# A change to a kernel

A Trainium2 kernel in raw Bass. Each change is traced through the code before it is run; then its result is given, and at the end why.

## The inputs

The reference program's inputs, by name, type and shape:

~~~text
x: float32 [4096, 256]
adj: int32 [4096, 4096]
L0_gnn_W_self: float32 [256, 256]
L0_gnn_b_self: float32 [256]
L0_gnn_W_nb: float32 [256, 256]
L0_gnn_b_nb: float32 [256]
L0_gnn_W_comb: float32 [512, 256]
L0_gnn_b_comb: float32 [256]
L0_ffn_Wg: float32 [256, 8]
L0_ffn_bg: float32 [8]
L0_ffn_W1: float32 [8, 256, 256]
L0_ffn_b1: float32 [8, 256]
L0_ffn_W2: float32 [8, 256, 256]
L0_ffn_b2: float32 [8, 256]
~~~

## The kernel

This version passes the check below. Parts that the changes do not touch are left out, as marked.

~~~python
import math
from contextlib import ExitStack
import concourse.bass as bass
from concourse import mybir
ALU = mybir.AluOpType
ACT = mybir.ActivationFunctionType
AX = mybir.AxisListType
F32 = mybir.dt.float32
F16 = mybir.dt.float16
F8 = mybir.dt.float8e4
BF16 = mybir.dt.bfloat16
I32 = mybir.dt.int32
U32 = mybir.dt.uint32
P = 128
Q = 32
G = P // Q
EPS = 1e-5
XS = 2.0 ** 11
def gnn_moe_kernel(nc, x, adj, W_self, b_self, W_nb, b_nb, W_comb, b_comb, Wg, bg, W1, b1, W2, b2, out):
    N, D = x.shape
    E, _, H = W1.shape
    NT = N // P
    B = 4
    NG = NT // B
    KT = D // P
    NQ = N // G
    TT = 2 * P
    CAP = N + TT
    ET = (2 * N + E * (TT - 1)) // TT
    EA = -(-(N - E * (TT - 1)) // TT)
    EB = ET - EA
    DUM = ET - 2 * N // TT
    ROWS = E * CAP + DUM * TT
    RW = D + 4
    TOK, EXP0, W0, DW = D, D + 1, D + 2, D + 3
    SEG = NG // 2 + 1
    RUNS = SEG * E
    def done_by(k):
        return (2 * B * P * (max(k, NG // 2 - 1) + 1) + E * (TT - 1)) // TT
    assert D == H == 2 * P and N % (G * P) == 0 and E == 8 and B == 4
    xs_dram = nc.dram_tensor("dispatched", (ROWS, RW), F32, kind="Internal").ap()
    yp_dram = nc.dram_tensor("pair_out", (2 * N, D), F32, kind="Internal").ap()
    x_v = x.rearrange("(g k c e) d -> g k c (e d)", g=G, k=NG, c=Q, e=B)
    out_v = out.rearrange("(g k c e) d -> g k c (e d)", g=G, k=NG, c=Q, e=B)
    adj_q = adj.rearrange("n (g j) -> (n g) j", g=G)
    adj_v = adj.rearrange("(b k r e) (g j) -> k e g r b j", b=G, k=NG, r=Q, e=B, g=G)
    yp_v = yp_dram[0:2 * N, :].rearrange("(k p e) d -> k p (e d)", k=NG, p=P, e=2 * B)
    with ExitStack() as ctx:
        def sb(name, shape, dt):
            return ctx.enter_context(nc.sbuf_tensor(name, shape, dt))
        def sem(name):
            return ctx.enter_context(nc.semaphore(name))
        bank = [ctx.enter_context(nc.psum_tensor(f"bank{i}", [P, 512], F32)) for i in range(8)]
# ... lines 54 to 63 left out
        emr, fms = bank[7][:, 2 * B * E:2 * B * E + 3], bank[6][:, 0:3]
        x_sb = sb("x_sb", [P, NT, D], F32)
        rows = sb("rows", [P, NT * RW], F32)
        row16 = rows[:, :].bitcast(F16).rearrange("p (t d) -> p t d", t=NT)
# ... lines 68 to 89 left out
        region = sb("region", [P, 1, E + 1], F32)
        carry = sb("carry", [P, NG], F32)
        st6 = sb("st6", [P, B, 6], F32)
        ve = sb("ve", [P, NT], F32)
# ... lines 94 to 134 left out
        NQT = N // TT
# ... lines 136 to 148 left out
        RY = 8
# ... lines 150 to 158 left out
        def cut_setup(n):
            cuts[0] += n
            assert cuts[0] <= 2 * E * KT * H
            return setup_mem[:, cuts[0] - n:cuts[0]]
# ... lines 163 to 172 left out
        def cut(n):
            cuts[1] += n
            assert cuts[1] <= 8 * NQ
            return ring[:, cuts[1] - n:cuts[1]]
        R = 8
# ... lines 178 to 183 left out
        ysb = rows_f[:, 0:2 * RY, 0:D].rearrange("p (a s) n -> p a s n", s=2)
        yin = [m.bitcast(F32).rearrange("p (a e k n) -> p a e k n", a=2, e=B, k=2)[:, a] for m in
               (z_lo[:, :, :].rearrange("p t n -> p (t n)"), maskT[:, :, :].rearrange("p a n -> p (a n)")) for a in range(2)]
        Y = len(yin)
        late = z_lo[:, :, :].rearrange("p t n -> p (t n)").bitcast(F32)
        taken = [0]
        def cut_late(n):
            taken[0] += n
            assert taken[0] <= NT * D // 2
            return late[:, taken[0] - n:taken[0]]
# ... lines 194 to 203 left out
        etp16 = [b_[:, :].bitcast(F16) for b_ in tps]
        mask32 = [mask[:, i].rearrange("p b j -> p (b j)").bitcast(U32).rearrange("p (b k w) -> p b k w", b=G, k=NG) for i in range(2)]
        maskT32 = [maskT[:, i].bitcast(U32).rearrange("p (k b w) -> p b k w", b=G, k=NG) for i in range(4)]
        maskT8 = [maskT[:, i].rearrange("p (k m e) -> p k m e", k=NG, e=B) for i in range(4)]
        s_w, s_small, s_b12 = sem("weights_loaded"), sem("small_loaded"), sem("expert_biases_loaded")
        s_x = [sem("x0_loaded"), sem("x1_loaded"), sem("x2_loaded"), sem("x4_loaded"), sem("x6_loaded")]
        s_iot, s_b2 = sem("table_iotas"), sem("b2_loaded")
        s_io, s_cst, s_idt, s_pad = sem("iotas"), sem("constants"), sem("identity"), sem("pad_rows")
        s_wtp, s_wtc, s_fold, s_wfh, s_scw = (sem(n) for n in (
            "weights_transposed", "wT_copied", "weights_folded", "fold_hi", "fold_scales"))
        s_gi = sem("gather_indices")
        s_fmx, s_fmr, s_fch, s_wf, s_bb, s_cp, s_cb = (sem(n) for n in (
            "fold_max", "fold_max_sums", "fold_chain", "fold_split", "bias_spread", "const_product", "const_row"))
        s_st, s_ve, s_rs, s_nb = sem("stats_chain"), sem("variance"), sem("rstd"), sem("norm_scales")
        s_xh, s_hiA, s_hiD, s_loD, s_loP = (sem(n) for n in (
            "normalised", "hi_by_scalar", "hi_by_vector", "lo_by_vector", "lo_by_pool"))
        s_agh, s_agl, s_atp, s_aev, s_zp = (sem(n) for n in (
            "agg_hi", "agg_lo", "agg_and_self_transposed", "agg_and_self_copied", "combined_product"))
        s_adj = [sem(f"adj_loaded{i}") for i in range(4)]
        s_mD, s_mA, s_T, s_mm = sem("mask_by_vector"), sem("mask_by_scalar"), sem("mask_transposed"), sem("neighbours_summed")
        s_dg, s_ts, s_x1, s_s2, s_ve2, s_rs2 = (sem(n) for n in (
            "degree_chain", "acc_read", "x1_made", "stats2_chain", "variance2", "rstd2"))
        s_xh2, s_hi2, s_lo2, s_tp2, s_xT2, s_lgp = (sem(n) for n in (
            "normalised2", "hi2", "lo2", "transposed2", "transposed2_copied", "logits_product"))
        s_lg = sem("logits")
        s_rc, s_both, s_sl, s_rkp, s_slot = (sem(n) for n in ("route_chain", "one_hots", "slot_chain", "ranks", "slots"))
        s_sc = [sem("first_half_dispatched"), sem("second_half_dispatched")]
        s_ew, s_emx, s_emr, s_ech, s_es, s_eh, s_el = (sem(n) for n in (
            "expert_weights_loaded", "expert_max", "expert_max_sums", "expert_chain", "expert_scales",
            "expert_hi", "expert_lo"))
        s_tch, s_tab, s_dum = (sem(n) for n in ("table_chain", "tables", "dummies_written"))
        s_padw, s_gap, s_pow, s_eb = sem("pads_written"), sem("logit_gaps"), sem("gap_powers"), sem("power_base")
        s_er = [sem(f"expert_rows_loaded{i}") for i in range(R)]
        s_etp, s_idc, s_exT, s_ehp, s_eg, s_ehi, s_elo, s_eyp, s_ey = (sem(n) for n in (
            "e_transposed", "e_numbers_copied", "e_transposed_copied", "e_hidden_product", "e_hidden", "e_hidden_hi", "e_hidden_lo",
            "e_out_product", "e_out"))
        s_ysc = [sem(f"outputs_scattered{i}") for i in range(RY)]
        s_padr = sem("pad_places")
        s_g2, s_gt = sem("gate_steps"), sem("outputs_weighted")
        s_yl, s_o1, s_o2, s_out = [sem(f"pairs_loaded{i}") for i in range(Y)], sem("first_added"), sem("second_added"), sem("out_written")
        class Chain:
            def __init__(self, eng, s, base):
                self.eng, self.s, self.base, self.n = eng, s, base, 0
            def __call__(self, ins):
                self.n += 1
                ins.then_inc(self.s, 1)
                self.eng.wait_ge(self.s, self.base + self.n)
        def flat(a, t):
            return a[:, at(t), :].rearrange("p o n -> p (o n)")
        def spread(a, n=B):
            return a[:, :].rearrange("p (o e) -> p o e", o=1).to_broadcast((P, n, E))
        def at(t, n=1):
            return slice(t, t + n) if isinstance(t, int) else bass.ds(t, n)
        def div(t, u, known, lag, n):
            return (known - lag) // n if known is not None else (unroll[0] // n) * kreg[0] + (u - lag) // n
        kreg, unroll = [None], [B]
        AGG, EVAC, X1, NORM, LOGIT, SCORE, HOT, SLOT = 3, 4, 5, 6, 7, 8, 11, 13
        PA, PZ, PT, PL, PR = 1, 2, 4, 5, 10
        EMAX, ESCALE, ESPLIT, PM = 2, 3, 4, 1
        GATE_STEPS = NT + SLOT - B + 1
        def steps(eng, step, peel, end, total=None, tail=0):
            run(eng, step, None, end)
        def run(eng, step, loops, end, n=B, done=0):
            for t in range(done, end):
                step(t, t, t)
        LAST_RANKS, EARLY_PE, EARLY_DVE = NT + PR - B, 2, 1
        TAB1 = EA
        def live(known, lag, total=None):
            total = NT if total is None else total
            return known is None or 0 <= known - lag < total
        def write_pad(eng, e):
            row = eng.value_load(padrow[0:1, e:e + 1], min_val=0, max_val=ROWS - TT)
            eng.dma_start(xs_dram[bass.ds(row, TT), :].rearrange("(p s) n -> p s n", s=2),
                          pad[:, :, :].to_broadcast((P, 2, RW))).then_inc(s_padw, 16)
        HI_DVE, LO_DVE = 24, 24
        def z_row(t):
            return z_hi[:, at(t), 0:D].rearrange("p o d -> p (o d)")
        def hi_made(eng, t):
            if t < HI_DVE:
                eng.wait_ge(s_hiA, t + 1)
            else:
                eng.wait_ge(s_hiD, t - HI_DVE + 1)
        def lo_made(eng, t):
            if t < LO_DVE:
                eng.wait_ge(s_loP, t + 1)
            else:
                eng.wait_ge(s_loD, t - LO_DVE + 1)
        def load_experts(eng, held, lags, t, u, known):
            kept = {j: r for j, r in held.get("tiles", {}).items() if u > 0}
            held["tiles"] = {}
            for lag in lags:
                if live(known, lag, ET):
                    held[lag] = kept.get(u - lag)
                    if held[lag] is None:
                        held[lag] = eng.value_load(tab[0:1, 1, at(t - lag)], min_val=0, max_val=E - 1)
                    kept[u - lag] = held[lag]
            held["tiles"] = {j: r for j, r in kept.items() if j > u - max(lags)}
        XCUT = (0, 1, 2, 4, 6, NG)
        def load_x(eng, i, quadrants):
            a, b = XCUT[i:i + 2]
            for g in quadrants:
                eng.dma_start(x_sb[Q * g:Q * g + Q, B * a:B * b, :].rearrange("p (k e) d -> p k (e d)", e=B),
                              x_v[g, a:b].rearrange("k c n -> c k n")).then_inc(s_x[i], 16)
        def apart(eng):
            eng.nop(nofuse=True)
        block = ctx.enter_context(nc.Block())
        @block.sync
        def _(sp):
            for i in range(len(XCUT) - 1):
                load_x(sp, i, (0, 1))
            def load_adj(t):
                s = 2 * (t % 2)
                if t >= 2:
                    sp.wait_ge(s_mD, t - 1)
                for g in range(G):
                    sp.dma_start(stage[Q * g:Q * g + Q, s], adj_v[t // B, t % B, g, :, 0:2, :]).then_inc(s_adj[s], 16)
            def load_expert(k):
                if k:
                    sp.wait_ge(s_el, 2 * k)
                for w, m in enumerate((W1, W2)):
                    sp.dma_start(wst[:, w], m[k].rearrange("(t p) n -> p t n", p=P)).then_inc(s_ew, 16)
            def write_dummy(i):
                q = E * CAP + i * TT
                sp.dma_start(xs_dram[q:q + TT, :].rearrange("(p s) n -> p s n", s=2),
                             pad[:, :, :].to_broadcast((P, 2, RW))).then_inc(s_dum, 16)
            for t in range(NT):
                if t == 2:
                    for w, b_ in enumerate((b_self, b_nb)):
                        sp.dma_start(bcol[:, w, :], b_.rearrange("(t p) -> p t", p=P), allow_slow_non_contiguous=True).then_inc(s_small, 16)
                    sp.dma_start(wg_f[:, :, :], Wg.rearrange("(t p) n -> p t n", p=P)).then_inc(s_small, 16)
                    sp.dma_start(const_bc[:, :], b_comb.rearrange("(o n) -> o n", o=1).to_broadcast((P, D))).then_inc(s_small, 16)
                    sp.dma_start(bg_bc[:, :], bg.rearrange("(o n) -> o n", o=1).to_broadcast((P, E))).then_inc(s_small, 16)
                    load_expert(0)
                    sp.wait_ge(s_pad, 2)
                if t >= 7 and t % B == 3:
                    load_expert((t - 3) // B)
                load_adj(t)
# ... lines 341 to 345 left out
            def load_rows(t):
                if t == 0:
                    sp.wait_ge(s_sc[0], 16 * NT)
                if t == EA:
                    sp.wait_ge(s_padr, 1)
                    for e in range(E):
                        write_pad(sp, e)
                    sp.wait_ge(s_dum, 16 * DUM)
                    sp.wait_ge(s_padw, 16 * E)
                    sp.wait_ge(s_tab, 4)
                    sp.wait_ge(s_sc[1], 16 * NT)
                a = t % R
                if t >= R:
                    sp.wait_ge(s_etp, t - R + 1)
                    sp.wait_ge(s_idc, t - R + 1)
                    apart(sp)
                row = sp.value_load(tab[0:1, 0, at(t)], min_val=0, max_val=ROWS - TT)
                sp.dma_start(erow_f[:, a], xs_dram[bass.ds(row, TT), :].rearrange("(p s) n -> p s n", s=2)).then_inc(s_er[a], 16)
                if t == R - 1:
                    sp.wait_ge(s_mm, NT)
                    sp.dma_start(b2_bc[:, :, :].rearrange("p e n -> p (e n)"),
                                 b2.rearrange("(o e) n -> o (e n)", o=1).to_broadcast((P, E * H))).then_inc(s_b2, 16)
            def load_pairs(k):
                if k == 0 or done_by(k) > done_by(k - 1):
                    for a in range(RY):
                        sp.wait_ge(s_ysc[a], 32 * -(-(done_by(k) - a) // RY))
                if k >= Y:
                    sp.wait_ge(s_o2, k - Y + 1)
                sp.dma_start(yin[k % Y].rearrange("p e k n -> p (e k n)"), yp_v[k]).then_inc(s_yl[k % Y], 16)
            def write_out(k):
                sp.wait_ge(s_o2, k + 1)
                for g in range(G):
                    sp.dma_start(out_v[g, k], x_sb[Q * g:Q * g + Q, B * k:B * k + B, :].rearrange("p e d -> p (e d)")).then_inc(s_out, 16)
            for t in range(ET):
                load_rows(t)
                if t >= ET - Y:
                    load_pairs(t - ET + Y)
            for k in range(Y, NG):
                load_pairs(k)
                for done in {4: (0,), 5: (1, 2), 6: (3, 4, 5)}.get(k, ()):
                    write_out(done)
            for k in (NG - 2, NG - 1):
                write_out(k)
            sp.wait_ge(s_out, 16 * G * NG)
        @block.gpsimd
        def _(pool):
            gp = nc.gpsimd
            gp.iota(diff[:, :], [[1, P]], base=0, channel_multiplier=-1).then_inc(s_io, 1)
            gp.memset(mhalf[:, :], -0.5).then_inc(s_io, 1)
            small = dict(channel_multiplier=0, allow_small_or_imprecise_dtypes=True)
            gp.iota(iota8[:, :], [[1, E]], base=0, **small).then_inc(s_io, 1)
            gp.iota(region[:, 0, :], [[CAP, E + 1]], base=0, **small).then_inc(s_io, 1)
            gp.iota(q256[:, :], [[TT, NQT]], base=0, **small).then_inc(s_iot, 1)
            gp.iota(tio[:, :], [[1, EB]], base=0, **small).then_inc(s_iot, 1)
            gp.memset(ebase[:, :, :], math.e).then_inc(s_eb, 1)
            gp.iota(row32[:, :, TOK:TOK + 1], [[2 * B * P, NG], [2, B], [0, 1]], base=0, channel_multiplier=2 * B).then_inc(s_io, 1)
            pool.wait_ge(s_io, 5)
            gp.memset(pad[:, :, :], 0.0).then_inc(s_pad, 1)
            pool.wait_ge(s_pad, 1)
            gp.iota(pad32[:, TOK:TOK + 1], [[0, 1]], base=2 * N, channel_multiplier=1).then_inc(s_pad, 1)
            pool.wait_ge(s_pad, 2)
            for g in range(G):
                if g:
                    pool.wait_ge(s_gi, g)
                gp.iota(gidx[Q * g:Q * g + Q, :], [[0, 1]], base=g, channel_multiplier=4 * B).then_inc(s_gi, 1)
            pool.wait_ge(s_gi, G)
            def rstd(k):
                pool.wait_ge(s_ve, k + 1)
                gp.tensor_tensor(rs[:, at(B * k, B)], ve[:, at(B * k, B)], mhalf[:, :], ALU.pow).then_inc(s_rs, 1)
                pool.wait_ge(s_rs, k + 1)
                gp.tensor_tensor(nbx[:, at(B * k, B)], mean[:, at(B * k, B)], rs[:, at(B * k, B)], ALU.mult).then_inc(s_nb, 1)
            def gather(t):
                s = 2 * (t % 2) + 1
                if t >= 2:
                    pool.wait_ge(s_mA, t - 1)
                for b in (2, 3):
                    gp.indirect_dma_start(
                        out=stage[:, s, b - 2, :], out_offset=None, in_=adj_q[:, :],
                        in_offset=bass.IndirectOffsetOnAxis(ap=gidx[:, 0:1], axis=0),
                        element_offset=(b * NQ + t // B * P + t % B) * N).then_inc(s_adj[s], 16)
            def dispatch(t):
                pool.wait_ge(s_lo2, t + 1)
                pool.wait_ge(s_hi2, t + 1)
                pool.wait_ge(s_slot, t // B + 1)
                for c in range(2):
                    gp.indirect_dma_start(
                        out=xs_dram[:, :], out_offset=bass.IndirectOffsetOnAxis(ap=slot[:, t, c:c + 1], axis=0),
                        in_=rows_f[:, t, :], in_offset=None).then_inc(s_sc[t // (NT // 2)], 16)
            def powers_of_e(k):
                if k == 0:
                    pool.wait_ge(s_eb, 1)
                pool.wait_ge(s_gap, k + 1)
                gp.tensor_tensor(egap[:, :, :], ebase[:, :, :], dgap[:, :, :], ALU.pow).then_inc(s_pow, 1)
            def lo(t):
                hi_made(pool, t)
                apart(pool)
                gp.tensor_tensor(flat(z_lo, t), xh[:, t % 4, :], z_row(t), ALU.subtract).then_inc(s_loP, 1)
            rstd(0)
            rstd(1)
            for t in range(LO_DVE):
                if t % B == 0 and t // B + 2 < NG:
                    rstd(t // B + 2)
                lo(t)
                if t in (5, 13):
                    gather(t // 8)
            pool.dma_start(b1c[:, :, :], b1.rearrange("e (t p) -> p e t", p=P), allow_slow_non_contiguous=True).then_inc(s_b12, 16)
            pool.wait_ge(s_pad, 2)
            sent = 0
            for s in range(GATE_STEPS + 1):
                if 0 <= s - X1 < NT:
                    t = s - X1
                    pool.wait_ge(s_ve2, t + 1)
                    gp.tensor_tensor(rs[:, t:t + 1], ve[:, t:t + 1], mhalf[:, 0:1], ALU.pow).then_inc(s_rs2, 1)
                if s >= 12 and s % B == 0:
                    powers_of_e(s // B - 3)
                if PL + 2 <= s < NT:
                    pool.wait_ge(s_lgp, s - PL - 1)
                if s + 2 < NT:
                    gather(s + 2)
                for _ in range(1 if s < NT - 2 else 2):
                    if sent < B * ((s - SLOT) // B + 1):
                        dispatch(sent)
                        sent += 1
            def scatter(t):
                a = t % RY
                pool.wait_ge(s_idc, t + 1)
                pool.wait_ge(s_gt, t + 1)
                for s in range(2):
                    gp.indirect_dma_start(
                        out=yp_dram[:, :], out_offset=bass.IndirectOffsetOnAxis(ap=enum[:, a, s:s + 1], axis=0),
                        in_=ysb[:, a, s, :], in_offset=None, bounds_check=2 * N - 1, oob_is_err=False).then_inc(s_ysc[a], 16)
            for t in range(ET):
                scatter(t)
        @block.scalar
        def _(act):
            sc = nc.scalar
            for i in range(len(XCUT) - 1):
                load_x(act, i, (2, 3))
            for w, m in enumerate((W_self, W_nb)):
                act.dma_start(wraw[:, w], m.rearrange("(t p) n -> p t n", p=P)).then_inc(s_w, 16)
            act.dma_start(wraw[:, 2:4].rearrange("p w t n -> p (w t) n"),
                          W_comb.rearrange("(t p) n -> p t n", p=P)).then_inc(s_w, 16)
            act.wait_ge(s_cst, 1)
            sc.activation(unused[:, :], m100[:, :], ACT.Sigmoid)
            def masks(t, u, known):
                s = 2 * (u % 2) + 1
                act.wait_ge(s_adj[s], 32 * (div(t, u, known, 0, 2) + 1))
                if known is None or known >= 2:
                    act.wait_ge(s_T, t - 1)
                apart(act)
                sc.activation(mask[:, u % 2, 2:4, :], stage[:, s], ACT.Sigmoid, bias=m100[:, 0:1], scale=200.0,
                              saturate=False).then_inc(s_mA, 1)
            for t in range(NT):
                if t >= 4:
                    lo_made(act, t - 4)
                if t % B == 0:
                    act.wait_ge(s_nb, t // B + 1)
                sc.activation(xh[:, t % 4, :], flat(x_sb, t), ACT.Identity, bias=nbx[:, at(t)],
                              scale=rs[:, at(t)]).then_inc(s_xh, 1)
                if 0 < t <= HI_DVE:
# ... lines 506 to 515 left out
            def main_step(t, u, known):
                if live(known, AGG):
                    j, r = t - AGG, (u - AGG) % 4
                    act.wait_ge(s_dg, 2 * j + 2)
                    sc.activation(row16[:, at(j), 0:D].rearrange("p o d -> p (o d)"), acc[r % 2][:, 0:D], ACT.Copy, scale=rdeg[:, r:r + 1]).then_inc(s_agh, 1)
                if live(known, EVAC):
                    act.wait_ge(s_atp, t - EVAC + 1)
                    if known is None or known - EVAC >= 1:
                        act.wait_ge(s_zp, t - EVAC)
                    apart(act)
                    sc.copy(aT[:, :], etp16[0]).then_inc(s_aev, 1)
                if live(known, LOGIT):
                    act.wait_ge(s_tp2, t - LOGIT + 1)
                    if known is None or known - LOGIT >= 1:
                        act.wait_ge(s_lgp, t - LOGIT)
                    apart(act)
                    sc.copy(xT[:, :], tp2[:, :]).then_inc(s_xT2, 1)
                if live(known, NORM):
                    act.wait_ge(s_xh2, t - NORM + 1)
                    apart(act)
                    sc.copy(row16[:, at(t - NORM), 0:D].rearrange("p o d -> p (o d)"), xh[:, (u - NORM) % 2, :]).then_inc(s_hi2, 1)
                if live(known, 0) and known not in (0, 1):
                    masks(t, u, known)
                if u % B == ESPLIT % B and live(known, ESPLIT):
                    expert_hi(div(t, u, known, ESPLIT, B))
            def expert_hi(k):
                act.wait_ge(s_es, k + 1)
                for w in range(2):
                    sc.activation(w12[:, at(k), w, 0].rearrange("p o t n -> p (o t n)"), wst[:, w].rearrange("p t n -> p (t n)"),
                                  ACT.Copy, scale=s12[:, w:w + 1]).then_inc(s_eh, 1)
# ... lines 546 to 548 left out
            def gate_rows(j):
                a = j % RY
                act.wait_ge(s_ey, j + 1)
                act.wait_ge(s_idc, j + 1)
                apart(act)
                for s in range(2):
                    last = sc.activation(ysb[:, a, s, :], ysb[:, a, s, :], ACT.Copy, scale=gate[:, a, s:s + 1])
                last.then_inc(s_gt, 1)
            def expert_step(t, u, known):
                if known == TAB1:
                    act.wait_ge(s_tab, 4)
                ex = act.value_load(tab[0:1, 1, at(t)], min_val=0, max_val=E - 1)
                if known is None or known >= 2:
                    act.wait_ge(s_elo, t - 1)
                for h in range(KT):
                    act.wait_ge(s_ehp, 2 * t + h + 1)
                    sc.activation(ehid[:, u % 2, h, :], hps[2 * (u % 2) + h][:, 0:TT], ACT.Gelu,
                                  bias=b1c[:, bass.ds(ex, 1), h], scale=sc1[:, bass.ds(ex, 1)]).then_inc(s_eg, 1)
                act.wait_ge(s_eg, 2 * t + 2)
                if known is None or known >= 2:
                    act.wait_ge(s_eyp, t - 1)
                sc.activation(ehl[:, u % 2, 0].rearrange("p t n -> p (t n)"), ehid[:, u % 2].rearrange("p t n -> p (t n)"),
                              ACT.Copy, scale=shs[:, bass.ds(ex, 1)]).then_inc(s_ehi, 1)
                if t >= GATED:
                    gate_rows(t - GATED)
            GATED = 2
            act.wait_ge(s_tab, 2)
            act.wait_ge(s_b12, 16)
            steps(act, expert_step, 2, ET, ET)
            for t in range(ET - GATED, ET):
                gate_rows(t)
        @block.vector
        def _(dve):
            v = nc.vector
            def stats_a(k):
                for e in range(B):
                    v.bn_stats(st6[:, e, :], flat(x_sb, B * k + e)).then_inc(s_st, 1)
                dve.wait_ge(s_st, 2 * B * k + B)
                for e in range(B):
                    if e == 0:
                        apart(dve)
                    v.bn_aggr(mv[:, e, :], st6[:, e, :]).then_inc(s_st, 1)
                dve.wait_ge(s_st, 2 * B * (k + 1))
                v.tensor_scalar(mean[:, at(B * k, B)], mv[:, :, 0], -1.0, None, ALU.mult)
                v.tensor_scalar(ve[:, at(B * k, B)], mv[:, :, 1],
                                EPS, XS ** -2, ALU.add, ALU.mult).then_inc(s_ve, 1)
            def powers(ch, out_, inv, mx):
                ch(v.tensor_scalar(mx, mx, 1e-30, None, ALU.max))
                ch(v.tensor_scalar(out_.bitcast(U32), mx.bitcast(U32), 0x7F800000, None, ALU.bitwise_and))
                ch(v.reciprocal(inv, out_))
            dve.wait_ge(s_io, 5)
            v.tensor_scalar(identf[:, :], diff[:, :], 0.0, None, ALU.is_equal).then_inc(s_idt, 1)
            v.tensor_scalar(ident[:, :], diff[:, :], 0.0, None, ALU.is_equal).then_inc(s_idt, 1)
            v.tensor_scalar(upper[:, :], diff[:, :], 0.0, None, ALU.is_gt).then_inc(s_idt, 1)
            v.memset(ones[:, :], 1.0).then_inc(s_idt, 1)
            v.memset(m100[:, :], -100.0).then_inc(s_cst, 1)
            v.memset(onesE[:, :], 1.0).then_inc(s_cst, 1)
            v.memset(z_hi[:, :, D:D + 1], 1.0).then_inc(s_cst, 1)
            v.memset(base[:, :, :], 0.0)
            v.memset(carry[:, :], 1.0).then_inc(s_cst, 1)
            dve.wait_ge(s_cst, 4)
            v.memset(carry[:, 0:1], 0.0).then_inc(s_cst, 1)
            v.memset(cmin[:, 0:1], 0.0).then_inc(s_cst, 1)
            for k in range(NG):
                if k in XCUT:
                    dve.wait_ge(s_x[XCUT.index(k)], 16 * G)
                stats_a(k)
            def masks(t, u, known):
                s = 2 * (u % 2)
                if known is None or known >= 2:
                    dve.wait_ge(s_T, t - 1)
                dve.wait_ge(s_adj[s], 64 * (div(t, u, known, 0, 2) + 1))
                apart(dve)
                v.tensor_scalar(mask[:, u % 2, 0:2, :], stage[:, s], 0.0, None, ALU.is_gt, saturate=False).then_inc(s_mD, 1)
            def mask_transpose(t, u, known):
                dve.wait_ge(s_mD, t + 1)
                dve.wait_ge(s_mA, t + 1)
                if known is None or known >= 4:
                    dve.wait_ge(s_mm, t - 3)
                v.transpose(maskT32[u % 4], mask32[u % 2]).then_inc(s_T, 1)
# ... lines 629 to 665 left out
            def main_step(t, u, known):
                if live(known, NORM):
                    i = t - NORM
                    dve.wait_ge(s_rs2, i + 1)
                    if known is None or known - NORM >= 2:
                        dve.wait_ge(s_hi2, i - 1)
                    v.tensor_scalar(xh[:, (u - NORM) % 2, :], flat(x_sb, i), mv2[:, (u - NORM) % 4, 0:1], rs[:, at(i)],
                                    ALU.subtract, ALU.mult).then_inc(s_xh2, 1)
                if live(known, AGG):
                    g_, p, q = t - AGG, acc[(u - AGG) % 2], (u - AGG) % 4
                    dve.wait_ge(s_mm, g_ + 1)
                    v.tensor_scalar(sdeg[:, q:q + 1], p[:, D:D + 1], 1.0, None, ALU.max).then_inc(s_dg, 1)
                    dve.wait_ge(s_dg, 2 * g_ + 1)
                    v.reciprocal(rdeg[:, q:q + 1], sdeg[:, q:q + 1]).then_inc(s_dg, 1)
                if live(known, X1):
                    j, r = t - X1, (u - X1) % 4
                    dve.wait_ge(s_zp, j + 1)
                    v.scalar_tensor_tensor(tsum[:, r % 2, :], zb, scw[:, 2:3], const_bc[:, :], ALU.mult, ALU.add).then_inc(s_ts, 1)
                if live(known, AGG):
                    dve.wait_ge(s_agh, g_ + 1)
                    v.scalar_tensor_tensor(row16[:, at(g_), D:2 * D].rearrange("p o d -> p (o d)"), p[:, 0:D], rdeg[:, q:q + 1],
                                           row16[:, at(g_), 0:D].rearrange("p o d -> p (o d)"), ALU.mult, ALU.subtract).then_inc(s_agl, 1)
                if live(known, X1):
                    dve.wait_ge(s_ts, j + 1)
                    v.scalar_tensor_tensor(flat(x_sb, j), tsum[:, r % 2, :], 0.0, flat(x_sb, j), ALU.max, ALU.add).then_inc(s_x1, 1)
                if live(known, NORM):
                    dve.wait_ge(s_hi2, i + 1)
                    v.tensor_tensor(row16[:, at(i), D:2 * D].rearrange("p o d -> p (o d)"), xh[:, (u - NORM) % 2, :],
                                    row16[:, at(i), 0:D].rearrange("p o d -> p (o d)"), ALU.subtract).then_inc(s_lo2, 1)
                if live(known, X1):
                    dve.wait_ge(s_x1, j + 1)
                    apart(dve)
                    v.bn_stats(st6[:, r, :], flat(x_sb, j)).then_inc(s_s2, 1)
                    dve.wait_ge(s_s2, 2 * j + 1)
                    apart(dve)
                    v.bn_aggr(mv2[:, r, :], st6[:, r, :]).then_inc(s_s2, 1)
                    dve.wait_ge(s_s2, 2 * j + 2)
                    v.tensor_scalar(ve[:, at(j)], mv2[:, r, 1:2], EPS, XS ** -2, ALU.add, ALU.mult).then_inc(s_ve2, 1)
                if live(known, 0) and known not in (0, 1):
                    masks(t, u, known)
                    mask_transpose(t, u, known)
                if u % B == EMAX % B and live(known, EMAX):
                    expert_max(div(t, u, known, EMAX, B))
                if u % B == ESCALE % B and live(known, ESCALE):
                    expert_scales(div(t, u, known, ESCALE, B))
                if u % B == ESPLIT % B and live(known, ESPLIT):
                    expert_lo(div(t, u, known, ESPLIT, B))
                if live(known, SCORE):
                    i = t - SCORE
                    dve.wait_ge(s_lgp, i + 1)
                    v.scalar_tensor_tensor(lg[:, (u - SCORE) % B, :], lbank[(u - SCORE) % 2][:, 0:E], scw[:, 3:4], bg_bc[:, :],
                                           ALU.mult, ALU.add).then_inc(s_lg, 1)
                if u % B == HOT % B and live(known, HOT):
                    choose(div(t, u, known, HOT, B))
                if u % B == SLOT % B and live(known, SLOT):
                    slots(div(t, u, known, SLOT, B))
                if known in (NT - 3, NT - 2, NT - 1):
                    table_early(known - NT + 3)
            def expert_max(k):
                dve.wait_ge(s_ew, 32 * (k + 1))
                dve.wait_ge(s_b12, 16)
                for w in range(2):
                    v.tensor_reduce(emx[:, w:w + 1], wst[:, w].rearrange("p t n -> p (t n)"), AX.X, ALU.max, apply_absolute_value=True)
                v.tensor_reduce(emx[:, 2:3], flat(b1c, k), AX.X, ALU.max, apply_absolute_value=True).then_inc(s_emx, 1)
            def expert_scales(k):
                dve.wait_ge(s_emr, k + 1)
                ch = Chain(dve, s_ech, 5 * k)
                v.tensor_copy(ecl[:, 0:2], emr[:, 0:2])
                ch(v.tensor_copy(ecl[:, 2:3], emr[:, 2:3]))
                ch(v.scalar_tensor_tensor(ecl[:, 2:3], emr[:, 0:1], float(D), ecl[:, 2:3], ALU.mult, ALU.add))
                powers(ch, ep2[:, :], ein[:, :], ecl[:, :])
                v.tensor_scalar(sc1[:, at(k)], ep2[:, 0:1], 2.0 ** -14 / XS, None, ALU.mult)
                v.tensor_scalar(shs[:, at(k)], ein[:, 2:3], 2.0 ** 14, None, ALU.mult)
                v.scalar_tensor_tensor(sc2[:, at(k)], ep2[:, 2:3], 2.0 ** -28, ep2[:, 1:2], ALU.mult, ALU.mult)
                v.tensor_scalar(s12[:, :], ein[:, 0:2], 2.0 ** 14, None, ALU.mult).then_inc(s_es, 1)
            def expert_lo(k):
                dve.wait_ge(s_eh, 2 * k + 2)
                for w in range(2):
                    v.scalar_tensor_tensor(w12[:, at(k), w, 1].rearrange("p o t n -> p (o t n)"),
                                           wst[:, w].rearrange("p t n -> p (t n)"), s12[:, w:w + 1],
                                           w12[:, at(k), w, 0].rearrange("p o t n -> p (o t n)"),
                                           ALU.mult, ALU.subtract).then_inc(s_el, 1)
# ... lines 748 to 771 left out
            HN = 6 + B - 1
            def slots(k):
# ... lines 774 to 780 left out
                ch(v.tensor_tensor(rk[:, :, :], rbank[:, 0:B * E].rearrange("p (b e) -> p b e", b=B),
                                   region[:, :, 0:E].to_broadcast((P, B, E)), ALU.add))
                if k >= NG // 2 - 1:
                    v.tensor_copy(cntt[:, k - NG // 2 + 1, :], tbank)
                for c in range(2):
                    last = v.tensor_tensor(pick[:, c], hot[:, c], rk[:, :, :], ALU.mult)
# ... lines 787 to 789 left out
            TCH = (0, 6, 9)
            def table_early(part):
                ch = Chain(dve, s_tch, TCH[part])
                count, mine = cntt[:, 0, :], slice(0, EA)
                if part == 0:
                    dve.wait_ge(s_iot, 2)
# ... lines 796 to 812 left out
            LCH = (10, 17, 19, 21)
            def table_late(part):
                ch = Chain(dve, s_tch, LCH[part])
                mine = slice(EA, ET)
                def runs(a):
                    return a.rearrange("p (o r) -> p o r", o=1).to_broadcast((P, EB, RUNS))
                if part == 0:
                    v.tensor_tensor(padrow[:, :], cntt[:, SEG - 1, :], region[:, 0, 0:E], ALU.add).then_inc(s_padr, 1)
                    v.tensor_copy(full[:, 0:E], early[:, :])
                    v.tensor_copy(start[:, RUNS:RUNS + 1], region[:, 0, E:E + 1])
# ... lines 823 to 845 left out
            def expert_step(t, u, known):
# ... lines 847 to 868 left out
                                           shs[:, bass.ds(ex, 1)], ehl[:, r, 0].rearrange("p t n -> p (t n)"),
                                           ALU.mult, ALU.subtract).then_inc(s_elo, 1)
                    a, b = j % RY, j % R
                    if j >= RY:
                        dve.wait_ge(s_ysc[a], 32 * (j // RY))
                    apart(dve)
                    v.scalar_tensor_tensor(gate2[:, r, :], erow32[:, b, :, EXP0], texp[:, at(j)], erow_f[:, b, :, DW],
                                           ALU.not_equal, ALU.mult).then_inc(s_g2, 1)
                    v.scalar_tensor_tensor(enum[:, a, :], erow32[:, b, :, EXP0], texp[:, at(j)], erow32[:, b, :, TOK],
                                           ALU.not_equal, ALU.add)
                    dve.wait_ge(s_g2, j + 1)
                    v.tensor_tensor(gate[:, a, :], gate2[:, r, :], erow_f[:, b, :, W0], ALU.add).then_inc(s_idc, 1)
                if known in (1, 2, 3, 4):
                    table_late(known - 1)
                if known in COMBINE:
                    combine(COMBINE.index(known))
            COMBINE = (32, 33, 35, 36, 38, 41)
            def combine(k):
                dve.wait_ge(s_yl[k % Y], 16 * (k // Y + 1))
                xk = x_sb[:, B * k:B * k + B, :]
                v.tensor_tensor(xk, xk, yin[k % Y][:, :, 0, :], ALU.add).then_inc(s_o1, 1)
                dve.wait_ge(s_o1, k + 1)
                v.tensor_tensor(xk, xk, yin[k % Y][:, :, 1, :], ALU.add).then_inc(s_o2, 1)
            for t in range(EARLY_DVE):
                expert_step(t, t, t)
            for t in range(NT + HOT - B + 1, GATE_STEPS):
                main_step(t, t, t)
            run(dve, expert_step, None, ET + 3, done=EARLY_DVE)
            for k in range(len(COMBINE), NG):
                combine(k)
        @block.tensor
        def _(pe):
            mm = nc.tensor.matmul
            PARTS = ((0, 0), (1, 0), (0, 1))
            pe.wait_ge(s_idt, 1)
            pe.wait_ge(s_w, 48)
            for w in range(2):
                for kt in range(KT):
                    for dt in range(KT):
                        last = nc.tensor.transpose(wps[w][:, kt * D + dt * P:kt * D + dt * P + P],
                                                   wraw[:, w, dt, kt * P:kt * P + P], identf[:, :])
                last.then_inc(s_wtp, 1)
            pe.wait_ge(s_wtc, 2)
            for dt in range(KT):
                for w in range(2):
                    for kt in range(KT):
                        last = mm(fold[dt][:, w * D:w * D + D], wT[:, w, kt, dt * P:dt * P + P], wraw[:, 2 + w, kt, :],
                                  start=(kt == 0), stop=(kt == KT - 1))
                last.then_inc(s_fold, 1)
            pe.wait_ge(s_bb, 2 * KT)
            for w in range(2):
                for kt in range(KT):
                    last = mm(cbank[:, 0:D], bbig[:, w, kt, :], wraw[:, 2 + w, kt, :],
                              start=(w + kt == 0), stop=(w + kt == KT))
            last.then_inc(s_cp, 1)
            pe.wait_ge(s_idt, 4)
            pe.wait_ge(s_fmx, 3)
            mm(fms, ones[:, :], fmx[:, 0:3], start=True, stop=True).then_inc(s_fmr, 1)
            def neighbours(u, half, first):
                n = NT // 2
                for i in range(n * half, n * half + n):
                    if first:
                        lo_made(pe, i)
                    a = maskT8[u % 4][:, i // B, :, i % B]
                    mm(acc[u % 2][:, 0:D + 1], a, z_hi[:, i, :], start=(i == 0), stop=False)
                    last = mm(acc[u % 2][:, 0:D], a, z_lo[:, i, :], start=False, stop=(i == NT - 1))
                return last
            def product(out_, lhs, w, first, final):
                n = 0
                for xp, wp in PARTS:
                    for kt in range(KT):
                        last = mm(out_, lhs(xp * KT + kt), w(wp, kt), start=(first and n == 0), stop=(final and n == 3 * KT - 1))
                        n += 1
                return last
            def main_step(t, u, known):
                if live(known, 0):
                    pe.wait_ge(s_T, t + 1)
                    if known is None or known >= 2:
                        pe.wait_ge(s_agl, t - 1)
                    apart(pe)
                    neighbours(u, 0, known == 0)
                if u % B == PM and live(known, PM):
                    k = div(t, u, known, PM, B)
                    pe.wait_ge(s_emx, k + 1)
                    if known is None or known - PM >= 3 * B:
                        pe.wait_ge(s_slot, k - 2)
                    mm(emr, ones[:, :], emx[:, 0:3], start=True, stop=True).then_inc(s_emr, 1)
                if live(known, 0):
                    neighbours(u, 1, known == 0).then_inc(s_mm, 1)
                if live(known, PZ):
                    j = t - PZ
                    if known == PZ:
                        pe.wait_ge(s_wf, KT + 2)
                    pe.wait_ge(s_aev, j + 1)
                    if known is None or known - PZ >= 1:
                        pe.wait_ge(s_ts, j)
                    product(zb, lambda q: aT[:, (2 * KT + q) * P:(2 * KT + q) * P + P], lambda wp, kt: wf[:, wp, kt, 0:D], True, False)
                    product(zb, lambda q: aT[:, q * P:q * P + P], lambda wp, kt: wf[:, wp, kt, D:2 * D], False, True).then_inc(s_zp, 1)
                if live(known, PA):
                    j = t - PA
                    pe.wait_ge(s_agl, j + 1)
                    if known is None or known - PA >= 1:
                        pe.wait_ge(s_aev, j)
                    apart(pe)
                    for q in range(2 * KT):
                        nc.tensor.transpose(etp16[0][:, q * P:q * P + P], row16[:, at(j), q * P:q * P + P].rearrange("p o d -> p (o d)"), ident[:, :])
                    for q in range(2 * KT):
                        z = (z_hi, z_lo)[q // KT][:, at(j), q % KT * P:q % KT * P + P].rearrange("p o d -> p (o d)")
                        last = nc.tensor.transpose(etp16[0][:, (2 * KT + q) * P:(2 * KT + q) * P + P], z, ident[:, :])
                    last.then_inc(s_atp, 1)
                if live(known, PT):
                    j = t - PT
                    pe.wait_ge(s_lo2, j + 1)
                    if known is None or known - PT >= 1:
                        pe.wait_ge(s_xT2, j)
                    apart(pe)
                    for q in range(2 * KT):
                        last = nc.tensor.transpose(tp2[:, q * P:q * P + P],
                                                   row16[:, at(j), q * P:q * P + P].rearrange("p o d -> p (o d)"), ident[:, :])
                    last.then_inc(s_tp2, 1)
                if live(known, PL):
                    j = t - PL
                    pe.wait_ge(s_xT2, j + 1)
                    if known is None or known - PL >= 2:
                        pe.wait_ge(s_lg, j - 1)
                    product(lbank[(u - PL) % 2][:, 0:E], lambda q: xT[:, q * P:q * P + P], lambda wp, kt: wg_s[:, wp, kt, :],
                            True, True).then_inc(s_lgp, 1)
                if u % B == PR % B and live(known, PR):
                    k = div(t, u, known, PR, B)
                    pe.wait_ge(s_both, k + 1)
                    pe.wait_ge(s_es, k + 3 if known is None else min(k + 3, E))
                    mm(rbank[:, 0:B * E], upper[:, :], both[:, :, :].rearrange("p b e -> p (b e)"), start=True, stop=False)
                    mm(rbank[:, 0:B * E], ones[:, :], base[:, 0:B, :].rearrange("p b e -> p (b e)"), start=False, stop=True)
                    mm(tbank, ones[:, :], base[:, B, :], start=True, stop=True).then_inc(s_rkp, 1)
            pe.wait_ge(s_idt, 2)
            pe.wait_ge(s_cst, 6)
            steps(pe, main_step, 3, LAST_RANKS)
            expert_of = {}
            def expert_step(t, u, known):
                if known == TAB1:
                    pe.wait_ge(s_tab, 4)
                if known == 1:
                    pe.wait_ge(s_lg, NT - 1)
                if known == EARLY_PE:
                    pe.wait_ge(s_slot, NG)
                load_experts(pe, expert_of, (1, 2), t, u, known)
                if live(known, 0, ET):
                    a = u % R
                    pe.wait_ge(s_er[a], 16 * (div(t, u, known, 0, R) + 1))
                    for q in range(2 * KT):
                        for s in range(2):
                            last = nc.tensor.transpose(etp16[u % 2][:, q * TT + s * P:q * TT + s * P + P],
                                                       erow[:, a, s, q * P:q * P + P], ident[:, :])
                    last.then_inc(s_etp, 1)
                if live(known, 1, ET):
                    j, r = t - 1, (u - 1) % 2
                    pe.wait_ge(s_exT, j + 1)
                    ex = expert_of[1]
                    for h in range(KT):
                        n = 0
                        for xp, wp in PARTS:
                            for kt in range(KT):
                                w = w12[:, bass.ds(ex, 1), 0, wp, kt, h * P:h * P + P].rearrange("p o n -> p (o n)")
                                last = mm(hps[2 * r + h][:, 0:TT], w, exT[:, r, (xp * KT + kt) * TT:(xp * KT + kt + 1) * TT],
                                          start=(n == 0), stop=(n == 3 * KT - 1))
                                n += 1
                        last.then_inc(s_ehp, 1)
                if live(known, 2, ET):
                    j, r = t - 2, (u - 2) % 2
                    ex = expert_of[2]
                    pe.wait_ge(s_elo, j + 1)
                    if known is None or known - 2 >= 2:
# ... lines 1041 to 1051 left out
            pe.wait_ge(s_el, 2 * E)
            for t in range(EARLY_PE):
                expert_step(t, t, t)
            main_step(LAST_RANKS, LAST_RANKS, LAST_RANKS)
            run(pe, expert_step, ((1, 5),), ET + 2, 2 * B, done=EARLY_PE)
_INS = ['x', 'adj', 'L0_gnn_W_self', 'L0_gnn_b_self', 'L0_gnn_W_nb', 'L0_gnn_b_nb', 'L0_gnn_W_comb', 'L0_gnn_b_comb',
        'L0_ffn_Wg', 'L0_ffn_bg', 'L0_ffn_W1', 'L0_ffn_b1', 'L0_ffn_W2', 'L0_ffn_b2']
def kernel(**inputs):
# ... lines 1060 to 1065 left out
    for name in _INS:
        a = _np.ascontiguousarray(inputs[name])
        arrays[f"in_{name}_dram"] = a
        args.append(nc.dram_tensor(f"in_{name}_dram", a.shape, _mybir.dt.from_np(a.dtype), kind="ExternalInput").ap())
    args.append(nc.dram_tensor("out_0_dram", inputs['x'].shape, _mybir.dt.float32, kind="ExternalOutput").ap())
# ... lines 1071 to 1074 left out
~~~

## The check

Each version is built for the chip and then run in the instruction-level simulator with its race detector on. The run must end, and the outputs must be finite and agree with the reference within bounds. A version can fail by a data race, a semaphore race, a deadlock, NaN or inf, wrong values, a read of memory that it has not written, or a refusal by the build. The simulator fills memory that was never written with NaN and refuses most reads of bytes that still belong to an earlier tile.

## Change 1, to the kernel above

~~~diff
--- before.py
+++ after.py
@@ -266,7 +266,7 @@
         def run(eng, step, loops, end, n=B, done=0):
             for t in range(done, end):
                 step(t, t, t)
-        LAST_RANKS, EARLY_PE, EARLY_DVE = NT + PR - B, 2, 1
+        LAST_RANKS, EARLY_PE, EARLY_DVE = NT + PR - B, 1, 1
         TAB1 = EA
         def live(known, lag, total=None):
             total = NT if total is None else total
@@ -304,6 +304,12 @@
             for g in quadrants:
                 eng.dma_start(x_sb[Q * g:Q * g + Q, B * a:B * b, :].rearrange("p (k e) d -> p k (e d)", e=B),
                               x_v[g, a:b].rearrange("k c n -> c k n")).then_inc(s_x[i], 16)
+        def write_half(eng, h):
+            eng.wait_ge(s_o2, NG + h)
+            t = NT - B + h * B // 2
+            for g in range(G):
+                eng.dma_start(out_v[g, NG - 1, :, h * B // 2 * D:(h + 1) * B // 2 * D],
+                              x_sb[Q * g:Q * g + Q, t:t + B // 2, :].rearrange("p e d -> p (e d)")).then_inc(s_out, 16)
         def apart(eng):
             eng.nop(nofuse=True)
         block = ctx.enter_context(nc.Block())
@@ -371,7 +377,12 @@
                         sp.wait_ge(s_ysc[a], 32 * -(-(done_by(k) - a) // RY))
                 if k >= Y:
                     sp.wait_ge(s_o2, k - Y + 1)
-                sp.dma_start(yin[k % Y].rearrange("p e k n -> p (e k n)"), yp_v[k]).then_inc(s_yl[k % Y], 16)
+                if k < NG - 1:
+                    sp.dma_start(yin[k % Y].rearrange("p e k n -> p (e k n)"), yp_v[k]).then_inc(s_yl[k % Y], 16)
+                else:
+                    for h in range(2):
+                        sp.dma_start(yin[k % Y][:, h * B // 2:(h + 1) * B // 2].rearrange("p e k n -> p (e k n)"),
+                                     yp_v[k, :, h * B * D:(h + 1) * B * D]).then_inc(s_yl[k % Y], 16)
             def write_out(k):
                 sp.wait_ge(s_o2, k + 1)
                 for g in range(G):
@@ -384,9 +395,9 @@
                 load_pairs(k)
                 for done in {4: (0,), 5: (1, 2), 6: (3, 4, 5)}.get(k, ()):
                     write_out(done)
-            for k in (NG - 2, NG - 1):
-                write_out(k)
-            sp.wait_ge(s_out, 16 * G * NG)
+            write_out(NG - 2)
+            write_half(sp, 0)
+            sp.wait_ge(s_out, 16 * G * (NG + 1))
         @block.gpsimd
         def _(pool):
             gp = nc.gpsimd
@@ -450,14 +461,17 @@
                     gather(t // 8)
             pool.dma_start(b1c[:, :, :], b1.rearrange("e (t p) -> p e t", p=P), allow_slow_non_contiguous=True).then_inc(s_b12, 16)
             pool.wait_ge(s_pad, 2)
+            LAST_POWERS = NT + X1
             sent = 0
             for s in range(GATE_STEPS + 1):
                 if 0 <= s - X1 < NT:
                     t = s - X1
                     pool.wait_ge(s_ve2, t + 1)
                     gp.tensor_tensor(rs[:, t:t + 1], ve[:, t:t + 1], mhalf[:, 0:1], ALU.pow).then_inc(s_rs2, 1)
-                if s >= 12 and s % B == 0:
+                if s >= 12 and s % B == 0 and s // B - 3 < NG - 1:
                     powers_of_e(s // B - 3)
+                if s == LAST_POWERS:
+                    powers_of_e(NG - 1)
                 if PL + 2 <= s < NT:
                     pool.wait_ge(s_lgp, s - PL - 1)
                 if s + 2 < NT:
@@ -577,6 +591,7 @@
             steps(act, expert_step, 2, ET, ET)
             for t in range(ET - GATED, ET):
                 gate_rows(t)
+            write_half(act, 1)
         @block.vector
         def _(dve):
             v = nc.vector
@@ -894,8 +909,15 @@
             for t in range(NT + HOT - B + 1, GATE_STEPS):
                 main_step(t, t, t)
             run(dve, expert_step, None, ET + 3, done=EARLY_DVE)
-            for k in range(len(COMBINE), NG):
+            for k in range(len(COMBINE), NG - 1):
                 combine(k)
+            for h in range(2):
+                dve.wait_ge(s_yl[Y - 1], 16 * (NG // Y + h))
+                t, es = NT - B + h * B // 2, slice(h * B // 2, (h + 1) * B // 2)
+                xh_ = x_sb[:, t:t + B // 2, :]
+                v.tensor_tensor(xh_, xh_, yin[Y - 1][:, es, 0, :], ALU.add).then_inc(s_o1, 1)
+                dve.wait_ge(s_o1, NG + h)
+                v.tensor_tensor(xh_, xh_, yin[Y - 1][:, es, 1, :], ALU.add).then_inc(s_o2, 1)
         @block.tensor
         def _(pe):
             mm = nc.tensor.matmul
@@ -1009,7 +1031,7 @@
                     pe.wait_ge(s_tab, 4)
                 if known == 1:
                     pe.wait_ge(s_lg, NT - 1)
-                if known == EARLY_PE:
+                if known == 2:
                     pe.wait_ge(s_slot, NG)
                 load_experts(pe, expert_of, (1, 2), t, u, known)
                 if live(known, 0, ET):
~~~

### Trace

1. Hunks in order.
- `EARLY_PE` goes from 2 to 1, so PE runs only `expert_step(0)` before `main_step(LAST_RANKS)`.
- New helper `write_half(eng, h)`: waits `s_o2`, sends half of the last group of `x_sb` to `out_v`, increments `s_out`.
- `load_pairs(NG-1)` becomes two DMAs into halves of one `yin` slot, both on `s_yl[k % Y]`.
- SP's tail: `write_out(NG - 2)`, `write_half(sp, 0)`, and a total of `16 * G * (NG + 1)`.
- Pool: `powers_of_e(NG - 1)` moves to `s == NT + X1`.
- ACT: `write_half(act, 1)` at the end.
- DVE: the last combine becomes two halves, waiting on `s_yl[Y - 1]`, `s_o1`.
- PE: the `s_slot` wait stays at `known == 2`.

2. Sizes. `COMBINE` ends at 41 and holds six groups, and `HI_DVE` is 24. With N = 4096: NT = 32, NG = 8, ET = (8192 + 2040)//256 = 39, ET + 2 = 41, which is consistent. `yin` has two buffers times two, so Y = 4. EVAC through SLOT give GATE_STEPS = 46 and LAST_RANKS = 38.

3. PE order. Does `main_step(38)` before `expert_step(1)` starve anything? `expert_step(0)` waits `s_er[0]`, fed by `load_rows(0)` after `s_sc[0]` reaches 512, that is, tiles 0 to 15 dispatched twice. `main_step(38)` handles ranks with k = (38-10)//4 = 7 and waits `s_both` 8 from `choose(7)`, DVE step 39, which precedes DVE's `expert_step(0)`. Then `expert_step(1)` waits `s_lg` 31 and `s_exT` 1, the latter from DVE's `expert_step(0)`, whose input `s_etp` 1 PE has already given. No cycle is visible. `expert_step` on DVE is partly left out.

4. PE banks. Could `hps[0]`, `hps[1]` or `etp16[1]`, written in `expert_step(1)`, now meet DVE's read of `rbank` or `tbank` in `slots(7)`? The bank assignments are in lines 54 to 63, left out, so the overlap cannot be settled from print. In the old order the reads of `hps[0]` and `hps[1]` by ACT ran beside the PE write of `rbank` with no wait between, so a shared bank would already have collided there; distinct banks are the likely reading for those two. The wait `pe.wait_ge(s_slot, NG)` still stands before step 2, as in the earlier version.

5. Pool's early powers. `LAST_POWERS` = 36. At s = 36 pool runs `powers_of_e(6)`, since 36//4 - 3 = 6 < 7, then `powers_of_e(7)`, which waits `s_gap` 8. The old place was s = 40. Can DVE reach `choose(7)` while pool stands still? The last `rstd` for tile 31 is issued at s = 35, before the stop. The last gather is s = 29. Powers 6 are issued before the wait, for `slots(6)` at DVE step 37. Dispatches: one per step from s = 13 to 29 makes 17, then two per step within the limit makes 24 by s = 34, more than the 16 that `s_sc[0]` needs. So PE's `expert_step(0)` and `main_step(38)` do not depend on a later pool step. `choose` and `slots` are partly left out, but no printed wait closes a loop.

6. `egap` is a single buffer. Could powers 7 overwrite powers 6 before use? `powers_of_e(7)` waits `s_gap` 8, produced in `choose(7)` at step 39, after `slots(6)` at step 37 in DVE's order. The consumer's exact line is left out; the order is the same as before the move, because the old s = 40 call carried the same wait. For s = 40 the guard `s // B - 3 < NG - 1` gives 7 < 7, false, so there is no repeat; s = 44 would give k = 8, also excluded.

7. Shapes of the halves. `yp_v[k]` has rows of 2*B*D = 8 D; h takes columns 4hD to 4(h+1)D, which is e in {2h, 2h+1} with both k. The destination `yin[3][:, 2h:2h+2]` flattens to 2*2*D = 4D. They match. `out_v[g, 7, :, 2hD:2(h+1)D]` matches `x_sb` tiles 28 + 2h and the next. All operands are SBUF float32 for DVE and DRAM/SBUF for DMA, which is legal.

8. Counts on the tail. `combine` covers k = 0 to 6, so `s_o1` and `s_o2` reach 7. Half 0 makes 8, half 1 makes 9. `dve.wait_ge(s_o1, NG + h)` is 8 and 9. `write_half` waits 8 on SP and 9 on ACT. Writes: seven `write_out` of four plus two halves of four give 36 DMAs, 576 = 16*4*9. The final SP wait therefore covers ACT's part. DVE's increments are in order, so these waits have one meaning each.

9. Slot reuse: `load_pairs(7)` waits `s_o2` 4, so `combine(3)` has finished reading `yin[3]` before either half is written. Sound.

10. `s_yl[3]`. The DMA of k = 3 leaves it at 16, and `combine(3)` waited 16 before `s_o2` 4, so that one has landed fully. Then SP issues half 0 and half 1 back to back, with no wait between, each `.then_inc(s_yl[k % Y], 16)`. DVE waits `16 * (NG // Y + h)`: 32 for h = 0 and 48 for h = 1. Does 32 mean that half 0 has landed?

11. The increment is not one step. The Trainium skill's page on DMA states that up to 16 engines finish independently, that each posts +1, and that on HWDGE two DMAs in flight on one semaphore let the earlier one's wait pass through the later one's increments; it asks for one semaphore per in-flight slot. Here the count 32 = 16 + 16 may be made of, say, 12 increments from half 0 and 4 from half 1. Being on the SP queue gives no help: the same page says that completion is not FIFO per issuing engine. Then `v.tensor_tensor(xh_, xh_, yin[Y - 1][:, es, 0, :], ...)` reads partitions of half 0 that have not arrived.

12. Does some other wait order half 0 before the read? DVE's preceding waits are `s_yl[2]` for k = 6 and `s_o1` 7; neither depends on half 0. Between the two issues SP has no `wait_ge`. Other shared semaphores in the printed code are waited at totals, such as `s_small`, `s_out` or `64 * (...)` on `s_adj`, or their next increment is held back by a consumer, as with `s_el` before `load_expert`. The wait for 48 is a total and is sound; the wait for 32 is not.

13. Weighing. The tail counts, shapes, pool move and PE reorder close in print, apart from bank names left out. The first fault is the partial wait of 32 on `s_yl[3]` with two DMAs in flight. It is present on every schedule as an ambiguous wait, though the values would be damaged only on an unlucky one. The forecast is that the detector reports a semaphore race there; a lenient treatment of two DMAs on one queue is the remaining way to pass.

Verdict before the run: it fails with a semaphore race (chance of passing: 14 in 100).

### Result

The version failed with a semaphore race.

~~~text
SemaphoreRace: DVE (I-7685) waits for semaphore $214 pairs_loaded3 >= 32, which can be met by SP (I-1099) (incremented it to 32) and also by SP (I-1100) (incremented it to 48): on hardware the wait may pass after either.
~~~

## Trying a fix

Steps 10 and 11 found it: `pairs_loaded3` is `s_yl[3]`, I-1099 and I-1100 are the half loads raising it to 32 and 48, and I-7685 is the h = 0 wait. Half 1 needs its own semaphore. No other printed wait shows the slip.

~~~diff
--- before.py
+++ after.py
@@ -239,5 +239,5 @@
             "e_out_product", "e_out"))
         s_ysc = [sem(f"outputs_scattered{i}") for i in range(RY)]
-        s_padr = sem("pad_places")
+        s_padr, s_yh = sem("pad_places"), sem("last_half_loaded")
         s_g2, s_gt = sem("gate_steps"), sem("outputs_weighted")
         s_yl, s_o1, s_o2, s_out = [sem(f"pairs_loaded{i}") for i in range(Y)], sem("first_added"), sem("second_added"), sem("out_written")
@@ -383,5 +383,5 @@
                     for h in range(2):
                         sp.dma_start(yin[k % Y][:, h * B // 2:(h + 1) * B // 2].rearrange("p e k n -> p (e k n)"),
-                                     yp_v[k, :, h * B * D:(h + 1) * B * D]).then_inc(s_yl[k % Y], 16)
+                                     yp_v[k, :, h * B * D:(h + 1) * B * D]).then_inc((s_yl[k % Y], s_yh)[h], 16)
             def write_out(k):
                 sp.wait_ge(s_o2, k + 1)
@@ -913,5 +913,5 @@
                 combine(k)
             for h in range(2):
-                dve.wait_ge(s_yl[Y - 1], 16 * (NG // Y + h))
+                dve.wait_ge((s_yl[Y - 1], s_yh)[h], (16 * (NG // Y), 16)[h])
                 t, es = NT - B + h * B // 2, slice(h * B // 2, (h + 1) * B // 2)
                 xh_ = x_sb[:, t:t + B // 2, :]
~~~

After the patch only half 0 can raise `s_yl[3]` from 16 to 32, and only half 1 raises `s_yh` to 16, so each wait has one meaning. Both loads stay in flight together. One more semaphore is taken; number 214 lies near the end of the list, so the 256 should suffice. The chief risk is a fault hidden behind this one, in the reordered PE and Pool steps whose banks and consumers are partly left out. Chance of passing: 86 in 100.

The patched version passed the check.

The run confirms that the split loads, the moved Pool step and the PE order pass together; no run tested one of them alone, and the patched version was not run on a chip. The patch cures the fault and adds no order: both half loads may still be in flight. It gives up one more semaphore and no part of the change. The printed code shows no other place to mend.

## Why change 1 failed

The deciding rule is settled from the tools' source: where two DMAs raise one semaphore, the increment that a `>=` wait does not count is safe only when it is ordered after the wait, or after the increments that the wait counted. Before the change group 7 was one DMA, so 32 was the full total. The Trainium skill's page on DMA records stale reads from this on trn2, so a chip is exposed too; this kernel was not run there.

The trace in hindsight. Steps 10 to 12 decided it.

- Step 2, "GATE_STEPS = 46": `NT + SLOT - B + 1` is 32 + 13 - 4 + 1 = 42.
- Step 5, "`LAST_POWERS` = 36": X1 is 5, so it is 37; powers 6 run at s = 36, powers 7 at s = 37.
- Step 5, "The last `rstd` for tile 31 is issued at s = 35": it is s = 36, still before the stop.
- Step 12, `s_small` as waited at a total: no wait on `s_small` is printed, so that example has no support in the code shown.

None of these touches the fault. Step 4 guessed at unprinted banks; steps 3, 5 and 6 leaned on left-out `choose`, `slots` and DVE `expert_step`. The patched version, whose hunks leave those reorderings in place, passed, which settles those doubts for the simulator only.

To carry over. When two DMAs raise one semaphore, look at each wait that counts the first but not the second. It is safe when the second's increments are ordered after that wait, or after the increments that it counted; issue order on one queue gives neither.
